# A change to a kernel

A Trainium2 kernel in raw Bass. Each change is traced through the code before it is run; then its result is given, and at the end why.

## The inputs

The reference program's inputs, by name, type and shape:

~~~text
x: float32 [1250, 512]
src: int32 [41250]
dst: int32 [41250]
L0_gnn_W1_rel: float32 [512, 512]
L0_gnn_b1: float32 [512]
L0_gnn_W1_root: float32 [512, 512]
L0_gnn_W2_rel: float32 [512, 512]
L0_gnn_b2: float32 [512]
L0_gnn_W2_root: float32 [512, 512]
L0_ffn_Wr: float32 [512, 8]
L0_ffn_W1: float32 [8, 512, 256]
L0_ffn_b1: float32 [8, 256]
L0_ffn_W2: float32 [8, 256, 512]
L0_ffn_b2: float32 [8, 512]
~~~

## The kernel

This version passes the check below. Parts that the changes do not touch are left out, as marked.

~~~python
import concourse.bass as bass
from concourse import mybir
from contextlib import ExitStack
F32, I32, BF16 = mybir.dt.float32, mybir.dt.int32, mybir.dt.bfloat16
ALU, ACT, AX = mybir.AluOpType, mybir.ActivationFunctionType, mybir.AxisListType
P = 128
N, E, D = 1250, 41250, 512
C = D // P
NX, F = 8, 256
FC = F // P
CAP = 512
NQ = -(-N // P)
NS = NQ * P
LIGHT = N - (NQ - 1) * P
SHADOW = P - LIGHT
DROWS = 125
DLEN = E // DROWS
SLOTS = 12
MAXR = 64
UNROLL = 4
AHEAD = 10
PEELED = 3 * UNROLL
MINR = PEELED + UNROLL + 1
RUN = MAXR + SLOTS + 4
ZERO = N
TROWS = N + 1 + P
BIG = 3.4028235e38
EPS = 1e-5
GROUP = 2
SUBS = SLOTS // GROUP
NW = NX // 2
LATE = 6
NPE = 4
SPANS = ((0, LIGHT), (P, NS))
SHIFTS = (27, 23, 19, 15, 11, 7, 3, 0)
NEWTON = 3
RSQRT = 4 + 2 * NEWTON
J = P // NX
NC = 10
CN = N // NC
KP = 2
TC = NC * KP
PAIRS = TC // 2
LCAP = 40
LW = MAXR + 8
LPAD = LCAP + 16
FIXED = 5
MINP = 2 * (FIXED + 1)
NEG = -3e38
PARTS = ((0, 112), (112, CN))
class Chain:
    def __init__(self, eng, sem):
        self.eng, self.sem, self.n = eng, sem, 0
    def do(self, ins):
        ins.then_inc(self.sem, 1)
        self.n += 1
        return self.n
    def link(self, ins):
        n = self.do(ins)
        self.eng.wait_ge(self.sem, n)
        return n
def build(nc, x, src, dst, w1_rel, b1, w1_root, w2_rel, b2, w2_root, wr, fw1, fb1, fw2, fb2, out):
    with ExitStack() as ctx:
        def sb(name, shape, dt=F32):
            return ctx.enter_context(nc.sbuf_tensor(name, shape, dt))
        def ps(name, shape, dt=F32):
            return ctx.enter_context(nc.psum_tensor(name, shape, dt))
        def sem(name):
            return ctx.enter_context(nc.semaphore(name))
        def dram(name, shape, dt=F32):
            return nc.dram_tensor(name, shape, dt, kind="Internal").ap()
        tab1 = dram("tab1", (N + 1, 2, D))
        tab2 = dram("tab2", (TROWS, 2, D))
        srcp = dram("srcp", (1, E + RUN), I32)
        dstf = dram("dstf", (DROWS, DLEN))
        recd = dram("recd", (N, 4), I32)
        rootd = dram("rootd", (NQ, P, D))
# ... lines 78 to 81 left out
        weights = sb("weights", [P, LATE * NX * D])
# ... lines 83 to 86 left out
        hot = weights[:, 4 * C * D:4 * C * D + NC * 3 * D // 2].bitcast(BF16).rearrange("p (c w d) -> p c w d", c=NC, w=3)
        idx1 = weights[:, 4 * C * D + NC * 3 * D // 2:4 * C * D + NX * C * F].bitcast(I32)
        accg = weights[:, LATE * NX * D - 2 * D:].rearrange("p (a d) -> p a d", a=2)
        late = weights[:, :].rearrange("p (b e d) -> p b e d", b=LATE, e=NX)
        HID = NX * FC * P
        mem = sb("mem", [P, SLOTS * D + NQ * 2 * D])
        rings = [mem[:, i:i + SLOTS * D].rearrange("p (a d) -> p a d", a=SLOTS) for i in (0, HID)]
        big = mem[:, SLOTS * D:]
        hT = mem[:, 0:HID].rearrange("p (e m) -> p e m", e=NX * FC)
        carry = sb("carry", [P, D])
        acc, agg = sb("acc", [P, 2, D]), sb("agg", [P, D])
# ... lines 98 to 100 left out
        idxf = sb("idxf", [P, NQ * MAXR + 2 * SLOTS], I32)
        early = mem[:, 0:3 * NQ * RUN].bitcast(I32)
        runs = early[:, 0:NQ * RUN].rearrange("p (q k) -> p q k", q=NQ)
        idxs = early[:, NQ * RUN:2 * NQ * RUN].rearrange("p (q k) -> p q k", q=NQ)
        within = mem[:, 2 * NQ * RUN:3 * NQ * RUN].rearrange("p (q k) -> p q k", q=NQ)
        lists = mem[:, 2400:2400 + NQ * LW].rearrange("p (q k) -> p q k", q=NQ)
        below = [mem[:, i:i + NQ * LW].rearrange("p (q k) -> p q k", q=NQ) for i in (3120, 3840)]
        tops = mem[:, 4560:4560 + NQ * NC * 8].rearrange("p (q c k) -> p q c k", q=NQ, c=NC)
        left = mem[:, 5360:5360 + NQ * LPAD].rearrange("p (q k) -> p q k", q=NQ)
        ldiff = mem[:, 3120:3120 + NQ * LPAD].rearrange("p (q k) -> p q k", q=NQ)
        tval, tloc = (mem[:, i:i + NQ * TC].rearrange("p (q k) -> p q k", q=NQ) for i in (3840, 4040))
        tsub = mem[:, 4240:4240 + NQ * TC].rearrange("p (q k) -> p q k", q=NQ)
        taken = mem[:, 3120:3120 + NQ * 24].rearrange("p (q k) -> p q k", q=NQ)
        tbits = mem[:, 3680:3680 + P].bitcast(BF16).rearrange("p (h m) -> p h m", h=2)
        ident, ones = sb("ident", [P, P]), sb("ones", [P, P])
        LT = sb("LT", [P, NS])
        slots1 = sb("slots1", [P, TC * P // 2])
        sel = [m[:, :].bitcast(BF16).rearrange("p (k m) -> p k m", k=TC) for m in (LT, slots1)]
        b2x = sb("b2x", [P, D])
        big_x = big[:, 0:NQ * D].rearrange("p (q d) -> p q d", q=NQ)
# ... lines 121 to 129 left out
        dg = mem[:, 0:2 * NPE * P].rearrange("p (u e m) -> p u e m", u=2, e=NPE)
        wst = mem[:, 3 * D:3 * D + 2 * P].rearrange("p (u m) -> p u m", u=2)
        row_t, row_j, row_d = (mem[:, HID + i * 3 * D:HID + i * 3 * D + NS] for i in range(3))
        residual = big[:, NQ * D:2 * NQ * D].rearrange("p (q d) -> p q d", q=NQ)
        wraw = weights[:, 8 * C * D:12 * C * D].rearrange("p (w c d) -> p w c d", w=4, c=C)
        dstA, dstB = LT[0:DROWS, 0:DLEN].bitcast(I32), LT[0:DROWS, DLEN:2 * DLEN]
        brow = sb("brow", [1, 2, D])
# ... lines 137 to 157 left out
        meta, meta1 = sb("meta", [1, 2 * NQ + 1], I32), sb("meta1", [1, 2 * NQ + 1], I32)
        evens, nvalid, base = sb("evens", [NQ, 1], I32), sb("nvalid", [P, NQ]), sb("base", [P, NC])
        fbk, fb2_ = sb("fbk", [P, NQ]), sb("fb2_", [P, NQ])
# ... lines 161 to 163 left out
        over, good, goodi = sb("over", [NQ, 2]), sb("good", [P, 1]), sb("goodi", [1, 1], I32)
        edges = mem[0:1, 5000:5000 + 2 * DLEN].bitcast(I32).rearrange("p (a l) -> p a l", a=2)
        ic = sb("ic", [P, SLOTS], I32)
        zrow = agg[0:1, :]
# ... lines 168 to 175 left out
        jji = sb("jji", [P, 1], I32)
# ... lines 177 to 180 left out
        pcol = sb("pcol", [P, 1])
# ... lines 182 to 188 left out
        pt0, pt1, pg = (prow[:, 512 * i:512 * i + 512] for i in range(3))
# ... lines 190 to 196 left out
        S = {n: sem("s_" + n) for n in names}
        s_gather = [sem(f"s_gather{j}") for j in range(SLOTS)]
        s_ic = [sem(f"s_ic{h}") for h in range(SUBS)]
        s_sel, s_hot = ([sem(f"{n}{u}") for u in range(2)] for n in ("s_sel", "s_hot"))
        s_rows = [sem(f"s_rows{q}") for q in range(NQ)]
        s_run = [sem(f"s_run{q}") for q in range(NQ)]
# ... lines 203 to 205 left out
        cv, ca, ct, cg = (Chain(e, sem(n)) for e, n in ((v, "c_vec"), (a, "c_act"), (t, "c_pe"), (g, "c_pool")))
        def after(eng, chain, n):
            eng.wait_ge(chain.sem, n)
# ... lines 209 to 228 left out
        def select(m, op, base, pat, mult, fill):
            return cg.do(g.affine_select(out=m, in_=m, compare_op=op, fill=fill, base=base, pattern=pat,
                                         channel_multiplier=mult))
# ... lines 232 to 241 left out
        n_ident = select(ident[:, :], ALU.not_equal, 0, [[-1, P]], 1, 1.0)
# ... lines 243 to 247 left out
        n_zrow = cg.do(g.memset(zrow[:, :], 0.0))
# ... lines 249 to 252 left out
                     allow_small_or_imprecise_dtypes=True))
        n_iota = cg.do(g.iota(jji[:, :], pattern=[[0, 1]], base=0, channel_multiplier=1))
        n_neg = cg.link(g.memset(negrow, NEG))
        n_hot0 = cg.do(g.memset(hot[96:P, :, :, :], 0.0))
        v.wait_ge(S["dst"], 16)
        n_dstB = cv.link(v.tensor_copy(dstB[:, :], dstA[:, :]))
        after(s, cv, n_dstB)
# ... lines 260 to 266 left out
        HQ = NQ // 2
# ... lines 268 to 291 left out
        for q in range(NQ):
            g.indirect_dma_start(big_rows[:, q, :], None, dstf,
                                 bass.IndirectOffsetOnAxis(rowi[:, q:q + 1], 0)).then_inc(s_rows[q], 16)
        for q in range(NQ):
            v.wait_ge(s_rows[q], 16)
            n2 = cv.link(v.tensor_scalar(junk[:, 0:DLEN], big_rows[:, q, :], node[:, q:q + 1], None, ALU.is_lt,
                                       ALU.add, accum_out=cnt[:, q:q + 1]))
# ... lines 299 to 309 left out
        def spread(col, diagf):
            return v.tensor_tensor(diagf.rearrange("p (q k) -> p q k", q=NQ),
                                   ident[:, :].unsqueeze(1).to_broadcast([P, NQ, P]),
                                   col.unsqueeze(2).to_broadcast([P, NQ, P]), ALU.mult)
        def row_on_all(col, diagf):
            after(t, cv, cv.do(spread(col, diagf)))
            return [ct.do(t.matmul(prow[:, i:i + 512], ones[:, :], diagf[:, i:i + 512], start=True, stop=True))
                    if i + 512 <= NS else
                    ct.do(t.matmul(prow[:, i:NS], ones[:, :], diagf[:, i:NS], start=True, stop=True))
                    for i in range(0, NS, 512)]
# ... lines 320 to 369 left out
        for lo, hi in PARTS:
            s.dma_start(tab1[0:N, 1, :].rearrange("(c p) d -> p c d", p=CN)[lo:hi], big_x[lo:hi, :, :])\
                .then_inc(S["tab"], 16)
        after(a, ca, n_norm)
        n_high = [ca.do(a.activation(hot[0:CN, c, 0, :], big_x[0:CN, c, :], ACT.Copy)) for c in range(NC)]
        after(a, cg, n_zrow)
        for tab in (tab1, tab2):
            for i in range(2):
                a.dma_start(tab[ZERO:ZERO + 1, i, :], zrow[:, :]).then_inc(S["tab"], 16)
        a.dma_start(srcp[0:1, E:E + RUN], zrow[:, 0:RUN].bitcast(I32)).then_inc(S["src"], 16)
        a.dma_start(rootd[0, 0:1, :], zrow[:, 0:D]).then_inc(S["hs"], 16)
        n_tab = 16 * 7
        ODALL = 16 + 32 * NQ
        t.wait_ge(S["w"], 64)
# ... lines 384 to 400 left out
        ca.do(a.activation(b1T[:, :], pt1[:, 0:NX * FC], ACT.Copy))
        n_wrx = ca.do(a.activation(wrx[:, :, :, :], wrs[:, :, :].unsqueeze(3).to_broadcast([P, C, NX, J]), ACT.Copy))
        n_wraw = ct.n
        v.wait_ge(S["recs"], 64)
        cv.do(v.tensor_copy(k0[:, :], k0i[:, :]))
        cv.do(v.tensor_copy(sdeg[:, :], recs[:, :, 2]))
        cv.do(v.tensor_copy(soff[:, :], recs[:, :, 1]))
# ... lines 408 to 418 left out
        after(g, cv, n)
        g.wait_ge(S["src"], 32)
        for q in range(NQ):
            g.indirect_dma_start(runs[:, q, :], None, srcp,
                                 bass.IndirectOffsetOnAxis(starti[:, q:q + 1], 1)).then_inc(s_run[q], 16)
        cv.do(v.memset(cap[:, 0:NQ - 1], -BIG))
        cv.link(v.tensor_scalar(k0s[:, :], shm[:, :], 2.0, -1.0, ALU.mult, ALU.add))
        cv.link(v.tensor_scalar(cap[:, NQ - 1:NQ], k0s[:, :], BIG, None, ALU.mult))
        after(v, cg, n_iota)
        cv.do(v.tensor_copy(pcol[:, :], jji[:, :]))
        cv.do(v.tensor_scalar(pos[:, :], sdeg[:, :], 0.0, None, ALU.is_gt))
        n_nodei = cv.do(v.tensor_copy(nodei[:, :], node[:, :]))
        cv.link(v.tensor_tensor(within[:, :, :], kio.unsqueeze(1).to_broadcast([P, NQ, RUN]),
                                scnt[:, :].unsqueeze(2).to_broadcast([P, NQ, RUN]), ALU.is_lt))
# ... lines 433 to 436 left out
        cv.link(v.tensor_tensor(nodef[:, 0:1], nodef[:, 0:1], k0s[:, :], ALU.add))
        n_nodeo = cv.do(v.tensor_copy(nodeo[:, :], nodef[:, :]))
        cv.do(v.memset(left[:, :, :], 0.0))
        for q in range(NQ):
            g.wait_ge(s_run[q], 16)
        for c in range(NC):
            after(g, ca, n_high[c])
            n = cg.do(g.tensor_tensor(residual[0:CN, c, :], big_x[0:CN, c, :], hot[0:CN, c, 0, :], ALU.subtract))
            after(a, cg, n)
            n_mid = ca.do(a.activation(hot[0:CN, c, 1, :], residual[0:CN, c, :], ACT.Copy))
        for c in range(NC):
            after(g, ca, n_mid - NC + 1 + c)
            n_low = cg.do(g.tensor_tensor(hot[0:CN, c, 2, :], residual[0:CN, c, :], hot[0:CN, c, 1, :], ALU.subtract))
        for lo, hi in ((0, HQ), (HQ, NQ)):
            for q in range(lo, hi):
                v.wait_ge(s_run[q], 16)
            n = cv.do(v.scalar_tensor_tensor(lists[:, lo:hi, :], runs[:, lo:hi, 0:LW], 1.0, within[:, lo:hi, 0:LW],
                                             ALU.add, ALU.mult))
# ... lines 455 to 501 left out
        def largest(it, n):
            for q in range(NQ):
                if n:
                    after(v, cv, n - NQ + 1 + q)
                m = cv.do(v.max(out=left[:, q, 8 * it:8 * it + 8], in_=lists[:, q, 0:MAXR]))
            return m
        def remove(it, n):
            for q in range(NQ):
                after(v, cv, n - NQ + 1 + q)
                m = cv.do(v.match_replace(out=lists[:, q, :], in_to_replace=left[:, q, 8 * it:8 * it + 8],
                                          in_values=lists[:, q, :], imm_value=0.0))
            return m
# ... lines 514 to 525 left out
        after(t, cv, n_nmax)
        ct.do(t.matmul(pl[0:1, 0:2 * NQ + 1], nmax[:, 0:1], tri[:, :], start=True, stop=True))
        n_starts = ct.do(t.matmul(pl[0:1, 32:32 + 2 * NQ + 1], nmax[:, 1:2], tri[:, :], start=True, stop=True))
        for h in range(2):
            n_tt = ct.do(t.transpose(pt0[0:NQ * TC // 2, h * P:h * P + P],
                                     tloc[:, h * NQ // 2:(h + 1) * NQ // 2, :].rearrange("p q k -> p (q k)"), ident[:, :]))
        after(a, ct, n_tt)
# ... lines 533 to 538 left out
        def selectors(q):
            a.dma_start(sel[q % 2].rearrange("p k m -> p (k m)"), ttd[q:q + 1, :].to_broadcast([P, TC * P]))\
                .then_inc(s_sel[q % 2], 16)
        a.wait_ge(S["bits"], 32)
        selectors(0)
        selectors(1)
        n = largest(1, n)
        after(v, ct, n_starts)
        cv.do(v.tensor_scalar(meta1[:, 0:NQ + 1], pl[0:1, 32:32 + NQ + 1], 0.5, None, ALU.mult))
        n_meta1 = cv.do(v.tensor_scalar(meta1[:, NQ + 1:], pl[0:1, 33 + NQ:33 + 2 * NQ], 0.5, -float(FIXED - 3),
                                        ALU.mult, ALU.add))
# ... lines 550 to 566 left out
                                       ALU.mult, ALU.subtract))
        cv.link(v.tensor_scalar(nvalid[:, :], fb2_[:, :], 2.0, 1.0, ALU.mult, ALU.add))
        cv.link(v.scalar_tensor_tensor(ldiff[:, :, :], left[:, :, :], 0.0, ldiff[:, :, :], ALU.is_gt, ALU.mult))
        starts1 = [v.value_load(meta1[0:1, q:q + 1], min_val=0, max_val=(NQ - 1) * LCAP // 2) * 2 for q in range(NQ)]
        for q in range(NQ):
            n_idx1 = cv.link(v.tensor_scalar(idx1[:, bass.ds(starts1[q], LPAD)], ldiff[:, q, :], good[:, :],
                                             nvalid[:, q:q + 1], ALU.mult, ALU.add))
        starts = [v.value_load(meta[0:1, q:q + 1], min_val=0, max_val=(NQ - 1) * MAXR) for q in range(NQ)]
        bc = fb2_[:, :].unsqueeze(2).to_broadcast([P, NQ, RUN])
        cv.link(v.tensor_tensor(idxs[:, :, :], runs[:, :, :], bc, ALU.subtract))
        cv.link(v.tensor_tensor(idxs[:, :, :], idxs[:, :, :], within[:, :, :], ALU.mult))
        cv.link(v.tensor_scalar(idxs[:, :, :], idxs[:, :, :], good[:, :], None, ALU.mult))
        for q in range(NQ):
            n_idxf = cv.link(v.tensor_scalar(idxf[:, bass.ds(starts[q], RUN)], idxs[:, q, :], 2.0,
                                             nvalid[:, q:q + 1], ALU.mult, ALU.add))
        after(g, cg, n_low)
        g.wait_ge(S["tab"], n_tab)
        after(g, cv, n_nodei)
        for q in range(NQ):
            g.indirect_dma_start(big_xs2[:, q, :], None, tab1.rearrange("n a d -> n (a d)"),
                                 bass.IndirectOffsetOnAxis(nodei[:, q:q + 1], 0)).then_inc(S["xs"], 16)
        v.wait_ge(S["tab"], n_tab)
        v.wait_ge(S["src"], 32)
        v.wait_ge(S["hs"], 16)
        cv.link(v.memset(carry[:, :], -BIG))
        after(s, cg, n_b2x)
        s.dma_start(b2x[0:P:J, :], fb2).then_inc(S["od"], 16)
        after(t, ca, ca.n)
        after(t, cv, n_meta)
        after(t, cg, n_low)
        t.wait_ge(S["neg"], 16)
        v.wait_ge(S["bits"], 32)
        v.sem_inc(S["done"], SLOTS)
        a.wait_ge(S["xs"], 16 * NQ)
        for l in range(2):
            last_l = l == 1
            if l == 1:
                a.wait_ge(S["xsd"], 16 * NQ)
                a.wait_ge(S["hs"], 16 * NQ + 16)
                a.wait_ge(S["sc"], 16 * NQ)
                a.wait_ge(S["general"], 2)
# ... lines 608 to 636 left out
            def load_indices(i, h):
                s.dma_start(ic[:, h * GROUP:(h + 1) * GROUP], lists_l[:, bass.ds((i * SUBS + h) * GROUP, GROUP)])\
                    .then_inc(s_ic[h], 16)
            after(s, cv, n_idxf)
            for h in range(SUBS):
                if l:
                    s.wait_ge(s_ic[h], ((c1 + (SUBS - 1 - h)) // SUBS + 1) * 16)
                load_indices(0, h)
            if l:
                s.wait_ge(S["pairs"], NQ * PAIRS)
                for e in range(NX):
                    s.dma_start(w1s[:, e, :, :], fw1[e, :, :].rearrange("(c p) f -> p c f", p=P)).then_inc(S["fw"], 16)
                s.wait_ge(S["fin"], NQ)
                s.dma_start(w2s[:, NX - 1, :, :], fw2[NX - 1, :, :].rearrange("(c p) f -> p c f", p=P))\
                    .then_inc(S["fw"], 16)
            def landed(i, h):
                before = (c1 + (SUBS - 1 - h)) // SUBS if l else 0
                for j in range(h * GROUP, (h + 1) * GROUP):
                    s.wait_ge(s_gather[j], (before + i + 1) * 16)
                    s.sem_inc(S["ready"], 1)
                load_indices(i + 1, h)
# ... lines 658 to 665 left out
            g.wait_ge(S["general"], l + 1)
            table = (tab1, tab2)[l].rearrange("n a d -> (n a) d")
            if l == 0:
                after(g, cv, n_idxf)
            else:
                g.wait_ge(S["xsd"], 16 * NQ)
                g.wait_ge(S["tab2"], 16 * NQ)
                g.wait_ge(S["x2s"], 16)
            if l == 0:
# ... lines 675 to 679 left out
            def gathers(i, h):
                before = (r1g + (SUBS - 1 - h)) // SUBS if l else 0
                g.wait_ge(S["done"], base + (i * SUBS + h) * GROUP + GROUP)
                g.sem_inc(S["apart_g"], 1)
                g.wait_ge(s_ic[h], (before + i + (l + 1)) * 16)
                g.sem_inc(S["apart_g"], 1)
                for j in range(h * GROUP, (h + 1) * GROUP):
                    g.indirect_dma_start(rings[l][:, j, :], None, table,
                                         bass.IndirectOffsetOnAxis(ic[:, j:j + 1], 0)).then_inc(s_gather[j], 16)
# ... lines 689 to 711 left out
                    v.sem_inc(S["apart_v"], 1)
# ... lines 713 to 726 left out
            def pe_pair(q, j):
                v.wait_ge(S["pairs"], q * PAIRS + (j + 1))
                if j:
                    v.wait_ge(S["pa"], q * PAIRS + j)
                    v.tensor_tensor(acc[:, :, :], acc[:, :, :], pp[j % 2][:, :, :], ALU.max).then_inc(S["pa"], 1)
                else:
                    v.tensor_copy(acc[:, :, :], pp[0][:, :, :]).then_inc(S["pa"], 1)
            def pool_pair(r, first=None):
                v.wait_ge(S["ready"], r * 2 + 2)
                v.wait_ge(S["done"], r * 2 + SLOTS)
                pair = rings[0].rearrange("p (h a) d -> p h a d", a=2)[:, bass.ds(r % SUBS, 1), :, :]\
                    .rearrange("p h a d -> p (h a) d")
                if first is None:
                    v.tensor_tensor(accg, accg, pair, ALU.max).then_inc(S["done"], 2)
                else:
                    v.scalar_tensor_tensor(accg, carry[:, :].unsqueeze(1).to_broadcast([P, 2, D]), first, pair,
                                           ALU.min, ALU.max).then_inc(S["done"], 2)
            def select_slots(q, u):
                v.wait_ge(s_sel[u], q // 2 * 16 + 16)
                v.sem_inc(S["apart_v"], 1)
                v.tensor_scalar(sel[u], sel[u], pcol[:, :], None, ALU.is_equal).then_inc(s_hot[u], 1)
            def vec_tile_1(q, u):
                first, last = isinstance(q, int) and q == 0, isinstance(q, int) and q == NQ - 1
                if isinstance(q, int):
                    lo = v.value_load(meta1[0:1, q:q + 1], min_val=0, max_val=(NQ - 1) * LCAP // 2)
                    m = v.value_load(meta1[0:1, NQ + 1 + q:NQ + 2 + q], min_val=MINP // 2 - 2, max_val=LCAP // 2 - 2)
                    col = cap[:, q:q + 1]
                else:
                    lo = v.value_load(meta1[0:1, bass.ds(q, 1)], min_val=0, max_val=(NQ - 1) * LCAP // 2)
                    m = v.value_load(meta1[0:1, bass.ds(NQ + 1 + q, 1)], min_val=MINP // 2 - 2, max_val=LCAP // 2 - 2)
                    col = cap[:, bass.ds(q, 1)]
                if not first:
                    v.wait_ge(S["fin"], q)
                    v.sem_inc(S["apart_v"], 1)
                pool_pair(lo, col)
                pe_pair(q, 0)
                pe_pair(q, 1)
                pool_pair(lo + 1)
                pe_pair(q, 2)
                pe_pair(q, 3)
                pool_pair(lo + 2)
                pe_pair(q, 4)
                if not last:
                    select_slots(q + 1, 1 - u)
                with v.Fori(3, m) as i:
                    pool_pair(lo + i)
                pe_pair(q, 5)
                pool_pair(lo + m)
                pe_pair(q, 6)
                pe_pair(q, 7)
                pool_pair(lo + m + 1)
                pe_pair(q, 8)
                pe_pair(q, 9)
                v.wait_ge(S["done"], (lo + m) * 2 + (SLOTS + 4))
                v.sem_inc(S["apart_v"], 1)
                v.wait_ge(S["pa"], q * PAIRS + PAIRS)
                v.sem_inc(S["apart_v"], 1)
                v.tensor_tensor(acc[:, :, :], acc[:, :, :], accg, ALU.max).then_inc(S["merge"], 1)
                v.wait_ge(S["merge"], 2 * q + 1)
                if not first:
                    v.wait_ge(S["aT"], q)
                v.tensor_tensor(acc[:, 0, :], acc[:, 0, :], acc[:, 1, :], ALU.max).then_inc(S["merge"], 1)
                v.wait_ge(S["merge"], 2 * q + 2)
                v.sem_inc(S["apart_v"], 1)
                v.tensor_scalar(agg[:, :], acc[:, 0, :], BIG, None, ALU.is_le).then_inc(S["gd"], 1)
                v.wait_ge(S["gd"], q + 1)
                v.scalar_tensor_tensor(agg[:, :], acc[:, 0, :], BIG, agg[:, :], ALU.min, ALU.mult).then_inc(S["fin"], 1)
                if first:
                    v.wait_ge(S["fin"], 1)
                    cv.link(v.tensor_copy(carry[:, :], agg[:, :]))
            def one_round(r, side=0, alternating=True):
                v.wait_ge(S["ready"], r8v + r + 1)
                v.wait_ge(S["done"], r8v + r + (SLOTS - 1 if alternating else SLOTS))
                v.tensor_tensor(acc[:, side, :], acc[:, side, :], rings[l][:, bass.ds(r % SLOTS, 1), :].rearrange("p a d -> p (a d)"),
                                ALU.max).then_inc(S["done"], 1)
            def rounds(lo, m, first=0):
                with v.Fori(first // UNROLL, m // UNROLL) as i:
                    for u in range(UNROLL):
                        one_round(lo + i * UNROLL + u, u % 2)
                with v.Fori(0, m % UNROLL + 1) as i:
                    one_round(lo + m // UNROLL * UNROLL + i, alternating=False)
# ... lines 808 to 822 left out
                v.sem_inc(S["apart_v"], 1)
                v.bn_aggr(mv2[:, :], st2[:, :]).then_inc(S["bn"], 1)
            def normalize(q):
                v.wait_ge(S["bn"], 2 * q + 2)
                v.sem_inc(S["apart_v"], 1)
                done = 0
                for ins in rsqrt_steps(rs2, mv2[:, 1:2], rva, rvb):
                    ins.then_inc(S["rc"], 1)
                    done += 1
                    v.wait_ge(S["rc"], q * RSQRT + done)
                v.tensor_scalar(xin[:, :], x2t[:, :], mv2[:, 0:1], rs2[:, 0:1], ALU.subtract, ALU.mult)\
                    .then_inc(S["xn"], 1)
            def vec_tile(q):
# ... lines 836 to 847 left out
                v.sem_inc(S["apart_v"], 1)
# ... lines 849 to 859 left out
                v.wait_ge(S["aT"], k + q)
                v.tensor_tensor(acc[:, 0, :], acc[:, 0, :], acc[:, 1, :], ALU.max).then_inc(S["init"], 1)
                v.wait_ge(S["init"], 3 * q + 3)
                v.sem_inc(S["apart_v"], 1)
                v.tensor_scalar(agg[:, :], acc[:, 0, :], BIG, None, ALU.is_le).then_inc(S["gd"], 1)
                v.wait_ge(S["gd"], k + q + 1)
                v.scalar_tensor_tensor(agg[:, :], acc[:, 0, :], BIG, agg[:, :], ALU.min, ALU.mult).then_inc(S["fin"], 1)
                v.wait_ge(S["fin"], k + q + 1)
                if first:
                    cv.link(v.tensor_copy(carry[:, :], agg[:, :]))
            if l == 0:
                select_slots(0, 0)
                vec_tile_1(0, 0)
                with v.Fori(0, NQ // 2 - 1) as i:
                    for u in range(2):
                        vec_tile_1(i * 2 + (1 + u), 1 - u)
                vec_tile_1(NQ - 1, 1)
            else:
                v.wait_ge(S["fin"], NQ)
                vec_tile(0)
                with v.Fori(1, NQ) as q:
# ... lines 881 to 896 left out
            def four(dst_bank, in_, event):
                for c in range(C):
                    ins = t.transpose(dst_bank[:, c * P:c * P + P], in_[:, c * P:c * P + P], ident[:, :])
                ins.then_inc(S[event], 1)
            def root_product(q):
                t.wait_ge(S["rin"], q + 1)
                four(pt0, xin, "rT")
                t.wait_ge(S["rTe"], q + 1)
                t.matmul(pg, ones[0:1, :], brow[0:1, 0, :], start=True, stop=False)
                for c in range(C):
                    t.matmul(pg, rootT[:, c, :], wroot[0][:, c, :], start=False, stop=False)
            def neighbours(q):
                t.wait_ge(S["fin"], l * NQ + (q + 1))
                four(pt1, agg, "aT")
            def neighbours_product(q):
                k = l * NQ
                t.wait_ge(S["aTe"], k + (q + 1))
                if l:
                    t.wait_ge(S["h2"], q)
                for c in range(C):
                    ins = t.matmul(pg, aggT[:, c, :], wrel[l][:, c, :], start=l == 1 and c == 0, stop=c == C - 1)
                ins.then_inc(S["gn"], 1)
            def next_root(q):
                t.wait_ge(S["h"], q * 2 + 2)
                four(pt1, hst, "hT")
            def next_root_product(q):
                t.wait_ge(S["hTe"], q + 1)
                t.matmul(pl[:, :], ones[0:1, :], brow[0:1, 1, :], start=True, stop=False)
                for c in range(C):
                    ins = t.matmul(pl[:, :], xnT[:, c, :], wroot[1][:, c, :], start=False, stop=c == C - 1)
                ins.then_inc(S["rp"], 1)
# ... lines 928 to 935 left out
                def up(w):
                    if w >= 2:
                        t.wait_ge(S["ge"], q * NW + (w - 1))
                    for b in range(2 * FC):
                        e, f = 2 * w + b // FC, b % FC
                        for c in range(C):
                            ins = t.matmul(ph[w % 2][:, b * P:b * P + P], w1s[:, e, c, f * P:f * P + P],
                                           xnT[:, c, :], start=c == 0, stop=c == C - 1)
                    ins.then_inc(S["hb"], 1)
                def down(w):
                    t.wait_ge(S["ge"], q * NW + (w + 1))
                    for e in range(2 * w, 2 * w + 2):
                        if e >= 2:
                            t.wait_ge(S["oe"], q * NX + (e - 1))
                        for f in range(FC):
                            ins = t.matmul(po[e % 2][:, :], hT[:, e * FC + f, :], w2s[:, e, f, :],
                                           start=f == 0, stop=f == FC - 1)
                        ins.then_inc(S["ob"], 1)
# ... lines 954 to 960 left out
            if l == 0:
                def pairs(q, u, js):
                    for j in js:
                        if j == 0:
                            t.wait_ge(s_hot[u], q // 2 + 1)
                        if j > 1 or not isinstance(q, int) or q:
                            t.wait_ge(S["pa"], q * PAIRS + (j - 1))
                        for k in range(KP):
                            for w in range(3):
                                ins = t.matmul(pp[j % 2][:, k, :], sel[u][:, j * KP + k, :], hot[:, j, w, :],
                                               start=w == 0, stop=w == 2)
                        ins.then_inc(S["pairs"], 1)
                def pe_tile(q, u):
                    pairs(q, u, (0, 1))
                    root_product(q - 1)
                    pairs(q, u, (2,))
                    neighbours(q - 1)
                    pairs(q, u, (3, 4))
                    neighbours_product(q - 1)
                    pairs(q, u, (5, 6))
                    next_root(q - 1)
                    pairs(q, u, (7, 8))
                    next_root_product(q - 1)
                    pairs(q, u, (9,))
                pairs(0, 0, range(PAIRS))
                with t.Fori(0, NQ // 2 - 1) as i:
                    for u in range(2):
# ... lines 988 to 996 left out
                def neighbours_product_0():
                    t.wait_ge(S["fin"], NQ + 1)
                    four(pt1, agg, "aT")
                    t.wait_ge(S["aTe"], NQ + 1)
                    for c in range(C):
                        ins = t.matmul(pg, aggT[:, c, :], wrel[1][:, c, :], start=c == 0, stop=c == C - 1)
                    ins.then_inc(S["gn"], 1)
# ... lines 1004 to 1010 left out
            def background(q):
                a.dma_start(xsd[bass.ds(q, 1), :, :].rearrange("a p d -> (a p) d"),
                            big_xs[:, bass.ds(q, 1), 0, :].rearrange("p a d -> p (a d)")).then_inc(S["xsd"], 16)
                a.dma_start(tab2[bass.ds(q * (N // NQ), N // NQ), 0, :], x[bass.ds(q * (N // NQ), N // NQ), :])\
                    .then_inc(S["tab2"], 16)
            def next_selectors(q, u):
                a.wait_ge(S["pairs"], q * PAIRS + PAIRS)
                a.dma_start(sel[u].rearrange("p k m -> p (k m)"), ttd[bass.ds(q + 2, 1), :].to_broadcast([P, TC * P]))\
                    .then_inc(s_sel[u], 16)
            def expert_weights(e):
                a.dma_start(w2s[:, bass.ds(e, 1), :, :].rearrange("p a c f -> p (a c) f"),
                            fw2[bass.ds(e, 1), :, :].rearrange("a (c p) f -> p (a c) f", p=P)).then_inc(S["fw"], 16)
            def act_tile_1(q):
                a.activation(xin[:, :], big_xs[:, bass.ds(q, 1), 1, :].rearrange("p a d -> p (a d)"), ACT.Copy)\
                    .then_inc(S["rin"], 1)
                a.wait_ge(S["rT"], q + 1)
                a.activation(rootT[:, :, :].rearrange("p c m -> p (c m)"), pt0, ACT.Copy).then_inc(S["rTe"], 1)
                a.wait_ge(S["aT"], q + 1)
                a.activation(aggT[:, :, :].rearrange("p c m -> p (c m)"), pt1, ACT.Copy).then_inc(S["aTe"], 1)
                a.wait_ge(S["gn"], q + 1)
                a.activation(hst[:, :], pg, ACT.Relu).then_inc(S["h"], 1)
                a.activation(big_xs[:, bass.ds(q, 1), 1, :].rearrange("p a d -> p (a d)"), pg, ACT.Relu)\
                    .then_inc(S["h"], 1)
                a.wait_ge(S["hT"], q + 1)
                a.activation(xnT[:, :, :].rearrange("p c m -> p (c m)"), pt1, ACT.Copy).then_inc(S["hTe"], 1)
                a.wait_ge(S["rp"], q + 1)
                a.wait_ge(S["hs"], 16 * q + 16)
                a.activation(x2t[:, :], pl[:, :], ACT.Copy).then_inc(S["r2"], 1)
                a.wait_ge(S["r2"], q + 1)
                a.dma_start(rootd[bass.ds(q, 1), :, :].rearrange("a p d -> (a p) d"), x2t[:, :]).then_inc(S["hs"], 16)
            def load_ahead(q):
                for m, d in ((xload, xsd), (rload, rootd)):
                    if isinstance(q, int):
                        a.dma_start(m[:, q % 2, :], d[q, :, :]).then_inc(S["xl"], 16)
                    else:
                        a.dma_start(m[:, bass.ds(q % 2, 1), :].rearrange("p u d -> p (u d)"),
                                    d[bass.ds(q, 1), :, :].rearrange("a p d -> (a p) d")).then_inc(S["xl"], 16)
            def evacuate_agg(q):
                a.wait_ge(S["aT"], NQ + q + 1)
                a.activation(aggT[:, :, :].rearrange("p c m -> p (c m)"), pt1, ACT.Copy).then_inc(S["aTe"], 1)
# ... lines 1051 to 1064 left out
                def gelus(w):
                    a.wait_ge(S["hb"], q * NW + (w + 1))
                    for b in range(2 * FC):
                        ef = 2 * w * FC + b
                        ins = a.activation(hT[:, ef, :], ph[w % 2][:, b * P:b * P + P], ACT.Gelu, bias=b1T[:, ef:ef + 1])
                    ins.then_inc(S["ge"], 1)
# ... lines 1071 to 1092 left out
            if l == 0:
# ... lines 1094 to 1097 left out
                with a.Fori(0, 3) as i:
                    for u in range(2):
                        next_selectors(i * 2 + u, u)
                        background(i * 2 + u)
                        act_tile_1(i * 2 + u)
                        expert_weights(i * 2 + u)
                next_selectors(6, 0)
                background(6)
                act_tile_1(6)
                expert_weights(6)
                next_selectors(7, 1)
                background(7)
                act_tile_1(7)
                with a.Fori(NX, NQ) as q:
                    background(q)
                    act_tile_1(q)
# ... lines 1114 to 1135 left out
        def digits(row, thr, atleast):
            cv.link(v.tensor_scalar(row_t, row, thr, None, ALU.is_ge, ALU.add, accum_out=cn[:, :]))
            cv.link(v.transpose(t32[:, :], cn[:, :].to_broadcast([P, 32])))
            cv.link(v.scalar_tensor_tensor(c32[:, :], t32[:, :], atleast, same[:, :], ALU.is_ge, ALU.mult,
                                           accum_out=dgt[:, :]))
# ... lines 1141 to 1171 left out
        UQ = NQ // 2
        def load(q):
            s.dma_start(late[:, q % LATE, :, :].rearrange("p e d -> p (e d)"),
                        yd[q, :, :, :].rearrange("p e d -> p (e d)")).then_inc(s_yl[q % LATE], 16)
# ... lines 1176 to 1195 left out
        def loaded(q):
            s.wait_ge(s_yl[q % LATE], 16 * (q // LATE + 1))
            s.sem_inc(S["y"], 1)
# ... lines 1199 to 1241 left out
                v.sem_inc(S["apart_v"], 1)
# ... lines 1243 to 1250 left out
NAMES = ["x", "src", "dst", "L0_gnn_W1_rel", "L0_gnn_b1", "L0_gnn_W1_root", "L0_gnn_W2_rel", "L0_gnn_b2",
         "L0_gnn_W2_root", "L0_ffn_Wr", "L0_ffn_W1", "L0_ffn_b1", "L0_ffn_W2", "L0_ffn_b2"]
def kernel(**inputs):
# ... lines 1254 to 1258 left out
    for name in NAMES:
        a = np.ascontiguousarray(inputs[name])
        arrays[f"in_{name}"] = a
        args.append(nc.dram_tensor(f"in_{name}", a.shape, mybir.dt.from_np(a.dtype), kind="ExternalInput").ap())
    out = nc.dram_tensor("out_0", (N, D), F32, kind="ExternalOutput").ap()
# ... lines 1264 to 1266 left out
~~~

## The check

Each version is built for the chip and then run in the instruction-level simulator with its race detector on. The run must end, and the outputs must be finite and agree with the reference within bounds. A version can fail by a data race, a semaphore race, a deadlock, NaN or inf, wrong values, a read of memory that it has not written, or a refusal by the build. The simulator fills memory that was never written with NaN and refuses most reads of bytes that still belong to an earlier tile. The race detector takes semaphore waits and drains, with what follows from them, as order. Queue order serves between TensorE's matmuls and transposes, except in the row-tile case below; on another engine it does not order a compute instruction's write after an earlier compute instruction's read, whatever the distance. It also counts as data races, when nothing orders them, two engines on one PSUM bank and 32-partition quadrant, reads included; two matmuls from different row tiles of one tiling mode into one bank and quadrant; and two Pool instructions in which different Q7 cores both read or both write the same 16 partitions, the cores being counted from each operand's start partition. A wait on an engine's compute instruction covers its earlier compute instructions. Most reads of SBUF or PSUM bytes last written under another tensor's name are refused, padding included.

## Change 1, to the kernel above

~~~diff
--- before.py
+++ after.py
@@ -113,6 +113,7 @@
         taken = mem[:, 3120:3120 + NQ * 24].rearrange("p (q k) -> p q k", q=NQ)
         tbits = mem[:, 3680:3680 + P].bitcast(BF16).rearrange("p (h m) -> p h m", h=2)
         ident, ones = sb("ident", [P, P]), sb("ones", [P, P])
+        nident, npcol = sb("nident", [P, P], BF16), sb("npcol", [P, 1])
         LT = sb("LT", [P, NS])
         slots1 = sb("slots1", [P, TC * P // 2])
         sel = [m[:, :].bitcast(BF16).rearrange("p (k m) -> p k m", k=TC) for m in (LT, slots1)]
@@ -130,7 +131,6 @@
         dg = mem[:, 0:2 * NPE * P].rearrange("p (u e m) -> p u e m", u=2, e=NPE)
         wst = mem[:, 3 * D:3 * D + 2 * P].rearrange("p (u m) -> p u m", u=2)
         row_t, row_j, row_d = (mem[:, HID + i * 3 * D:HID + i * 3 * D + NS] for i in range(3))
-        residual = big[:, NQ * D:2 * NQ * D].rearrange("p (q d) -> p q d", q=NQ)
         wraw = weights[:, 8 * C * D:12 * C * D].rearrange("p (w c d) -> p w c d", w=4, c=C)
         dstA, dstB = LT[0:DROWS, 0:DLEN].bitcast(I32), LT[0:DROWS, DLEN:2 * DLEN]
         brow = sb("brow", [1, 2, D])
@@ -253,7 +253,14 @@
                      allow_small_or_imprecise_dtypes=True))
         n_iota = cg.do(g.iota(jji[:, :], pattern=[[0, 1]], base=0, channel_multiplier=1))
         n_neg = cg.link(g.memset(negrow, NEG))
-        n_hot0 = cg.do(g.memset(hot[96:P, :, :, :], 0.0))
+        after(a, cg, n_zrow)
+        for tab in (tab1, tab2):
+            for i in range(2):
+                a.dma_start(tab[ZERO:ZERO + 1, i, :], zrow[:, :]).then_inc(S["tab"], 16)
+        a.dma_start(srcp[0:1, E:E + RUN], zrow[:, 0:RUN].bitcast(I32)).then_inc(S["src"], 16)
+        a.dma_start(rootd[0, 0:1, :], zrow[:, 0:D]).then_inc(S["hs"], 16)
+        after(a, cg, n_ident)
+        n_nident = ca.do(a.activation(nident[:, :], ident[:, :], ACT.Copy, scale=-1.0))
         v.wait_ge(S["dst"], 16)
         n_dstB = cv.link(v.tensor_copy(dstB[:, :], dstA[:, :]))
         after(s, cv, n_dstB)
@@ -292,6 +299,8 @@
         for q in range(NQ):
             g.indirect_dma_start(big_rows[:, q, :], None, dstf,
                                  bass.IndirectOffsetOnAxis(rowi[:, q:q + 1], 0)).then_inc(s_rows[q], 16)
+        after(g, cg, cg.n)
+        n_hot0 = cg.do(g.memset(hot[96:P, :, :, :], 0.0))
         for q in range(NQ):
             v.wait_ge(s_rows[q], 16)
             n2 = cv.link(v.tensor_scalar(junk[:, 0:DLEN], big_rows[:, q, :], node[:, q:q + 1], None, ALU.is_lt,
@@ -372,12 +381,6 @@
                 .then_inc(S["tab"], 16)
         after(a, ca, n_norm)
         n_high = [ca.do(a.activation(hot[0:CN, c, 0, :], big_x[0:CN, c, :], ACT.Copy)) for c in range(NC)]
-        after(a, cg, n_zrow)
-        for tab in (tab1, tab2):
-            for i in range(2):
-                a.dma_start(tab[ZERO:ZERO + 1, i, :], zrow[:, :]).then_inc(S["tab"], 16)
-        a.dma_start(srcp[0:1, E:E + RUN], zrow[:, 0:RUN].bitcast(I32)).then_inc(S["src"], 16)
-        a.dma_start(rootd[0, 0:1, :], zrow[:, 0:D]).then_inc(S["hs"], 16)
         n_tab = 16 * 7
         ODALL = 16 + 32 * NQ
         t.wait_ge(S["w"], 64)
@@ -401,6 +404,31 @@
         ca.do(a.activation(b1T[:, :], pt1[:, 0:NX * FC], ACT.Copy))
         n_wrx = ca.do(a.activation(wrx[:, :, :, :], wrs[:, :, :].unsqueeze(3).to_broadcast([P, C, NX, J]), ACT.Copy))
         n_wraw = ct.n
+        after(t, ca, n_wrx)
+        after(t, ca, n_nident)
+        n_low = {}
+        def middle(c):
+            b = (pt0, pt1, pg)[c % 3]
+            if c >= 3:
+                after(t, ca, n_low[c - 3])
+            after(t, ca, n_high[c])
+            ct.do(t.matmul(b[0:CN, :], ident[0:CN, 0:CN], big_x[0:CN, c, :], start=True, stop=False))
+            after(a, ct, ct.do(t.matmul(b[0:CN, :], nident[0:CN, 0:CN], hot[0:CN, c, 0, :], start=False, stop=True)))
+            n_mid[c] = ca.do(a.activation(hot[0:CN, c, 1, :], b[0:CN, :], ACT.Copy))
+        def low(c):
+            b = (pt0, pt1, pg)[c % 3]
+            after(t, ca, n_mid[c])
+            ct.do(t.matmul(b[0:CN, :], ident[0:CN, 0:CN], big_x[0:CN, c, :], start=True, stop=False))
+            ct.do(t.matmul(b[0:CN, :], nident[0:CN, 0:CN], hot[0:CN, c, 0, :], start=False, stop=False))
+            after(a, ct, ct.do(t.matmul(b[0:CN, :], nident[0:CN, 0:CN], hot[0:CN, c, 1, :], start=False, stop=True)))
+            n_low[c] = ca.do(a.activation(hot[0:CN, c, 2, :], b[0:CN, :], ACT.Copy))
+        n_mid = {}
+        middle(0)
+        middle(1)
+        for c in range(NC):
+            low(c)
+            if c + 2 < NC:
+                middle(c + 2)
         v.wait_ge(S["recs"], 64)
         cv.do(v.tensor_copy(k0[:, :], k0i[:, :]))
         cv.do(v.tensor_copy(sdeg[:, :], recs[:, :, 2]))
@@ -426,6 +454,7 @@
         cv.link(v.tensor_scalar(cap[:, NQ - 1:NQ], k0s[:, :], BIG, None, ALU.mult))
         after(v, cg, n_iota)
         cv.do(v.tensor_copy(pcol[:, :], jji[:, :]))
+        n_npcol = cv.do(v.tensor_scalar(npcol[:, :], jji[:, :], -1.0, None, ALU.mult))
         cv.do(v.tensor_scalar(pos[:, :], sdeg[:, :], 0.0, None, ALU.is_gt))
         n_nodei = cv.do(v.tensor_copy(nodei[:, :], node[:, :]))
         cv.link(v.tensor_tensor(within[:, :, :], kio.unsqueeze(1).to_broadcast([P, NQ, RUN]),
@@ -437,16 +466,6 @@
         cv.link(v.tensor_tensor(nodef[:, 0:1], nodef[:, 0:1], k0s[:, :], ALU.add))
         n_nodeo = cv.do(v.tensor_copy(nodeo[:, :], nodef[:, :]))
         cv.do(v.memset(left[:, :, :], 0.0))
-        for q in range(NQ):
-            g.wait_ge(s_run[q], 16)
-        for c in range(NC):
-            after(g, ca, n_high[c])
-            n = cg.do(g.tensor_tensor(residual[0:CN, c, :], big_x[0:CN, c, :], hot[0:CN, c, 0, :], ALU.subtract))
-            after(a, cg, n)
-            n_mid = ca.do(a.activation(hot[0:CN, c, 1, :], residual[0:CN, c, :], ACT.Copy))
-        for c in range(NC):
-            after(g, ca, n_mid - NC + 1 + c)
-            n_low = cg.do(g.tensor_tensor(hot[0:CN, c, 2, :], residual[0:CN, c, :], hot[0:CN, c, 1, :], ALU.subtract))
         for lo, hi in ((0, HQ), (HQ, NQ)):
             for q in range(lo, hi):
                 v.wait_ge(s_run[q], 16)
@@ -526,6 +545,7 @@
         after(t, cv, n_nmax)
         ct.do(t.matmul(pl[0:1, 0:2 * NQ + 1], nmax[:, 0:1], tri[:, :], start=True, stop=True))
         n_starts = ct.do(t.matmul(pl[0:1, 32:32 + 2 * NQ + 1], nmax[:, 1:2], tri[:, :], start=True, stop=True))
+        after(t, ca, n_low[NC - 1])
         for h in range(2):
             n_tt = ct.do(t.transpose(pt0[0:NQ * TC // 2, h * P:h * P + P],
                                      tloc[:, h * NQ // 2:(h + 1) * NQ // 2, :].rearrange("p q k -> p (q k)"), ident[:, :]))
@@ -539,6 +559,11 @@
         def selectors(q):
             a.dma_start(sel[q % 2].rearrange("p k m -> p (k m)"), ttd[q:q + 1, :].to_broadcast([P, TC * P]))\
                 .then_inc(s_sel[q % 2], 16)
+        def one_hot(q, u):
+            a.wait_ge(s_sel[u], q // 2 * 16 + 16)
+            a.activation(sel[u], sel[u], ACT.Abs, bias=npcol[:, :]).then_inc(s_hot[u], 1)
+            a.wait_ge(s_hot[u], q // 2 * 2 + 1)
+            a.activation(sel[u], sel[u], ACT.Relu, bias=ones[:, 0:1], scale=-1.0).then_inc(s_hot[u], 1)
         a.wait_ge(S["bits"], 32)
         selectors(0)
         selectors(1)
@@ -567,19 +592,27 @@
                                        ALU.mult, ALU.subtract))
         cv.link(v.tensor_scalar(nvalid[:, :], fb2_[:, :], 2.0, 1.0, ALU.mult, ALU.add))
         cv.link(v.scalar_tensor_tensor(ldiff[:, :, :], left[:, :, :], 0.0, ldiff[:, :, :], ALU.is_gt, ALU.mult))
-        starts1 = [v.value_load(meta1[0:1, q:q + 1], min_val=0, max_val=(NQ - 1) * LCAP // 2) * 2 for q in range(NQ)]
-        for q in range(NQ):
-            n_idx1 = cv.link(v.tensor_scalar(idx1[:, bass.ds(starts1[q], LPAD)], ldiff[:, q, :], good[:, :],
-                                             nvalid[:, q:q + 1], ALU.mult, ALU.add))
-        starts = [v.value_load(meta[0:1, q:q + 1], min_val=0, max_val=(NQ - 1) * MAXR) for q in range(NQ)]
+        n_lists = cv.do(v.tensor_scalar(fbk[:, 0:1], good[:, :], 2.0, None, ALU.mult))
         bc = fb2_[:, :].unsqueeze(2).to_broadcast([P, NQ, RUN])
         cv.link(v.tensor_tensor(idxs[:, :, :], runs[:, :, :], bc, ALU.subtract))
-        cv.link(v.tensor_tensor(idxs[:, :, :], idxs[:, :, :], within[:, :, :], ALU.mult))
-        cv.link(v.tensor_scalar(idxs[:, :, :], idxs[:, :, :], good[:, :], None, ALU.mult))
+        n_full = cv.do(v.tensor_tensor(idxs[:, :, :], idxs[:, :, :], within[:, :, :], ALU.mult))
+        after(a, cv, n_meta1)
+        starts1 = [a.value_load(meta1[0:1, q:q + 1], min_val=0, max_val=(NQ - 1) * LCAP // 2) * 2 for q in range(NQ)]
+        after(a, cv, n_npcol)
+        one_hot(0, 0)
+        after(a, cv, n_lists)
         for q in range(NQ):
-            n_idxf = cv.link(v.tensor_scalar(idxf[:, bass.ds(starts[q], RUN)], idxs[:, q, :], 2.0,
-                                             nvalid[:, q:q + 1], ALU.mult, ALU.add))
-        after(g, cg, n_low)
+            n_idx1 = ca.do(a.activation(idx1[:, bass.ds(starts1[q], LPAD)], ldiff[:, q, :], ACT.Identity,
+                                        bias=nvalid[:, q:q + 1], scale=good[:, :]))
+            after(a, ca, n_idx1)
+        one_hot(1, 1)
+        after(a, cv, n_full)
+        starts = [a.value_load(meta[0:1, q:q + 1], min_val=0, max_val=(NQ - 1) * MAXR) for q in range(NQ)]
+        for q in range(NQ):
+            n_idxf = ca.do(a.activation(idxf[:, bass.ds(starts[q], RUN)], idxs[:, q, :], ACT.Identity,
+                                        bias=nvalid[:, q:q + 1], scale=fbk[:, 0:1]))
+            after(a, ca, n_idxf)
+        after(g, ct, ct.n)
         g.wait_ge(S["tab"], n_tab)
         after(g, cv, n_nodei)
         for q in range(NQ):
@@ -593,7 +626,7 @@
         s.dma_start(b2x[0:P:J, :], fb2).then_inc(S["od"], 16)
         after(t, ca, ca.n)
         after(t, cv, n_meta)
-        after(t, cg, n_low)
+        after(t, ca, n_low[NC - 1])
         t.wait_ge(S["neg"], 16)
         v.wait_ge(S["bits"], 32)
         v.sem_inc(S["done"], SLOTS)
@@ -637,7 +670,7 @@
             def load_indices(i, h):
                 s.dma_start(ic[:, h * GROUP:(h + 1) * GROUP], lists_l[:, bass.ds((i * SUBS + h) * GROUP, GROUP)])\
                     .then_inc(s_ic[h], 16)
-            after(s, cv, n_idxf)
+            after(s, ca, n_idxf if l else n_idx1)
             for h in range(SUBS):
                 if l:
                     s.wait_ge(s_ic[h], ((c1 + (SUBS - 1 - h)) // SUBS + 1) * 16)
@@ -666,7 +699,7 @@
             g.wait_ge(S["general"], l + 1)
             table = (tab1, tab2)[l].rearrange("n a d -> (n a) d")
             if l == 0:
-                after(g, cv, n_idxf)
+                after(g, ca, n_idx1)
             else:
                 g.wait_ge(S["xsd"], 16 * NQ)
                 g.wait_ge(S["tab2"], 16 * NQ)
@@ -741,10 +774,6 @@
                 else:
                     v.scalar_tensor_tensor(accg, carry[:, :].unsqueeze(1).to_broadcast([P, 2, D]), first, pair,
                                            ALU.min, ALU.max).then_inc(S["done"], 2)
-            def select_slots(q, u):
-                v.wait_ge(s_sel[u], q // 2 * 16 + 16)
-                v.sem_inc(S["apart_v"], 1)
-                v.tensor_scalar(sel[u], sel[u], pcol[:, :], None, ALU.is_equal).then_inc(s_hot[u], 1)
             def vec_tile_1(q, u):
                 first, last = isinstance(q, int) and q == 0, isinstance(q, int) and q == NQ - 1
                 if isinstance(q, int):
@@ -766,8 +795,6 @@
                 pe_pair(q, 3)
                 pool_pair(lo + 2)
                 pe_pair(q, 4)
-                if not last:
-                    select_slots(q + 1, 1 - u)
                 with v.Fori(3, m) as i:
                     pool_pair(lo + i)
                 pe_pair(q, 5)
@@ -782,15 +809,10 @@
                 v.wait_ge(S["pa"], q * PAIRS + PAIRS)
                 v.sem_inc(S["apart_v"], 1)
                 v.tensor_tensor(acc[:, :, :], acc[:, :, :], accg, ALU.max).then_inc(S["merge"], 1)
-                v.wait_ge(S["merge"], 2 * q + 1)
+                v.wait_ge(S["merge"], q + 1)
                 if not first:
                     v.wait_ge(S["aT"], q)
-                v.tensor_tensor(acc[:, 0, :], acc[:, 0, :], acc[:, 1, :], ALU.max).then_inc(S["merge"], 1)
-                v.wait_ge(S["merge"], 2 * q + 2)
-                v.sem_inc(S["apart_v"], 1)
-                v.tensor_scalar(agg[:, :], acc[:, 0, :], BIG, None, ALU.is_le).then_inc(S["gd"], 1)
-                v.wait_ge(S["gd"], q + 1)
-                v.scalar_tensor_tensor(agg[:, :], acc[:, 0, :], BIG, agg[:, :], ALU.min, ALU.mult).then_inc(S["fin"], 1)
+                v.tensor_tensor(agg[:, :], acc[:, 0, :], acc[:, 1, :], ALU.max).then_inc(S["fin"], 1)
                 if first:
                     v.wait_ge(S["fin"], 1)
                     cv.link(v.tensor_copy(carry[:, :], agg[:, :]))
@@ -862,13 +884,12 @@
                 v.wait_ge(S["init"], 3 * q + 3)
                 v.sem_inc(S["apart_v"], 1)
                 v.tensor_scalar(agg[:, :], acc[:, 0, :], BIG, None, ALU.is_le).then_inc(S["gd"], 1)
-                v.wait_ge(S["gd"], k + q + 1)
+                v.wait_ge(S["gd"], q + 1)
                 v.scalar_tensor_tensor(agg[:, :], acc[:, 0, :], BIG, agg[:, :], ALU.min, ALU.mult).then_inc(S["fin"], 1)
                 v.wait_ge(S["fin"], k + q + 1)
                 if first:
                     cv.link(v.tensor_copy(carry[:, :], agg[:, :]))
             if l == 0:
-                select_slots(0, 0)
                 vec_tile_1(0, 0)
                 with v.Fori(0, NQ // 2 - 1) as i:
                     for u in range(2):
@@ -962,7 +983,7 @@
                 def pairs(q, u, js):
                     for j in js:
                         if j == 0:
-                            t.wait_ge(s_hot[u], q // 2 + 1)
+                            t.wait_ge(s_hot[u], q // 2 * 2 + 2)
                         if j > 1 or not isinstance(q, int) or q:
                             t.wait_ge(S["pa"], q * PAIRS + (j - 1))
                         for k in range(KP):
@@ -979,9 +1000,8 @@
                     neighbours_product(q - 1)
                     pairs(q, u, (5, 6))
                     next_root(q - 1)
-                    pairs(q, u, (7, 8))
+                    pairs(q, u, (7, 8, 9))
                     next_root_product(q - 1)
-                    pairs(q, u, (9,))
                 pairs(0, 0, range(PAIRS))
                 with t.Fori(0, NQ // 2 - 1) as i:
                     for u in range(2):
@@ -1020,13 +1040,15 @@
             def expert_weights(e):
                 a.dma_start(w2s[:, bass.ds(e, 1), :, :].rearrange("p a c f -> p (a c) f"),
                             fw2[bass.ds(e, 1), :, :].rearrange("a (c p) f -> p (a c) f", p=P)).then_inc(S["fw"], 16)
-            def act_tile_1(q):
+            def act_tile_1(q, u=None):
                 a.activation(xin[:, :], big_xs[:, bass.ds(q, 1), 1, :].rearrange("p a d -> p (a d)"), ACT.Copy)\
                     .then_inc(S["rin"], 1)
                 a.wait_ge(S["rT"], q + 1)
                 a.activation(rootT[:, :, :].rearrange("p c m -> p (c m)"), pt0, ACT.Copy).then_inc(S["rTe"], 1)
                 a.wait_ge(S["aT"], q + 1)
                 a.activation(aggT[:, :, :].rearrange("p c m -> p (c m)"), pt1, ACT.Copy).then_inc(S["aTe"], 1)
+                if u is not None:
+                    one_hot(q + 2, u)
                 a.wait_ge(S["gn"], q + 1)
                 a.activation(hst[:, :], pg, ACT.Relu).then_inc(S["h"], 1)
                 a.activation(big_xs[:, bass.ds(q, 1), 1, :].rearrange("p a d -> p (a d)"), pg, ACT.Relu)\
@@ -1099,15 +1121,15 @@
                     for u in range(2):
                         next_selectors(i * 2 + u, u)
                         background(i * 2 + u)
-                        act_tile_1(i * 2 + u)
+                        act_tile_1(i * 2 + u, u)
                         expert_weights(i * 2 + u)
                 next_selectors(6, 0)
                 background(6)
-                act_tile_1(6)
+                act_tile_1(6, 0)
                 expert_weights(6)
                 next_selectors(7, 1)
                 background(7)
-                act_tile_1(7)
+                act_tile_1(7, 1)
                 with a.Fori(NX, NQ) as q:
                     background(q)
                     act_tile_1(q)
~~~

### Trace

1. The hunks in order.
 - New SBUF tiles `nident` (BF16) and `npcol`; `residual` goes.
 - The zero-row DMAs on `zrow` (`S["tab"]`, `S["src"]`, `S["hs"]`) move up. ACT makes `nident`, and the `n_hot0` memset moves behind the row gathers.
 - `middle`/`low` split x into three bf16 parts through PE in `pt0`, `pt1`, `pg`; the Pool subtracts and Pool's `s_run` waits go.
 - The `n_tt` transposes wait on `n_low[NC - 1]`.
 - `one_hot` on ACT replaces `select_slots` on Vector, and `s_hot` steps by 2.
 - `idx1` and `idxf` are written by ACT, with `fbk[:, 0:1]` as the doubled `good`.
 - Pool and SP wait on `n_idx1` (SP on `n_idxf` for l=1).
 - `vec_tile_1` forms `agg` with one max; `merge` and `gd` counts change. `pe_tile` moves pair 9, and `act_tile_1` takes `u`.

2. Does the moved zero-row DMA read a ready row? `after(a, cg, n_zrow)` precedes it. `zrow` is row 0 of `agg`, first overwritten in `vec_tile_1`. Before that Vector waits `S["tab"]` at 16·7, `S["src"]` at 32 and `S["hs"]` at 16, so all its readers have landed. Uses of `S["src"]` in left-out lines cannot be seen.

3. The `hot` memset covers partitions 96..127, and ACT later writes 0..124, so the overlap 96..124 needs memset first. No printed line before `n_high` waits on it; lines 320 to 369, where such a wait may stand, are left out. The base had the same dependence, and the memset still precedes those lines in program order.

4. PE split, by hand. c=0 uses `pt0`: PE waits `n_high[0]`, does ident·x (fp32) with start, then nident·high (bf16) with stop. ACT waits for that, then writes `hot[..., 1, :]`. c=1 does the same in `pt1`. `low(0)` waits `n_mid[0]`, so ACT's read of `pt0` is over before `start=True` rewrites it. `middle(2)` takes `pg`. `middle(3)` takes `pt0` after `n_low[0]`; `middle(9)` takes `pt0` after `n_low[6]`. Each `start=True` clears the bank's bits, and only one group is open per bank. The output is 125 × 512 fp32, exactly one bank. Each operand pair has one dtype family, and off-diagonal products are zero, so x − high comes out correctly. `n_tt` writes `pt0` after `n_low[9]`. Earlier use of `pt1` by `b1T` is closed by `after(t, ca, n_wrx)`.

5. Is `big_x` free when `big_xs2` is gathered over it? `after(g, ct, ct.n)` covers the last `low` matmul. That chain also covers ACT's `n_high` reads through PE's waits, and `S["tab"]` covers the table DMAs.

6. `one_hot` values: `Abs(sel − p)` then `Relu(1 − that)` gives 1 exactly on equality; small integers are exact in bf16. The second activation waits `s_hot[u] >= q // 2 * 2 + 1`. Trips: q=0 takes the count to 2 and PE waits 2; q=2 takes it to 4 and PE waits 4; q=8 to 10, PE waits 10. `next_selectors(q)` rewrites `sel[u]` after `S["pairs"]` reaches 10q+10, so PE has finished with it. `npcol` is covered by `n_npcol`. All of tiles 2 to 9 are served by q=0..7.

7. Deadlock by the new place of `one_hot(q + 2, u)`? ACT has already given `aTe` q+1 before it. Its only foreign wait is the selector DMA, issued earlier in the same tile. PE needs `h` for `next_root`, which ACT supplies after `gn`. Pair 9 before `next_root_product` needs only `pa`, supplied by Vector independently. No cycle.

8. `vec_tile_1`: `merge` rises once per tile, and the wait is q+1. The write of `agg` follows `S["aT"] >= q`, so the transposes of the former `agg` are done. The next tile's write of `acc` and `accg` stands behind `S["fin"] >= q`. The dropped clamp only altered values above BIG, and the gathered or selected values are finite. In layer 2 `gd` starts from zero, and q+1 matches the printed increments; part of `vec_tile` is left out.

9. `idx1`: `ldiff`, `nvalid` and `good` are complete at `n_lists`, because each earlier writer was linked. `starts1` stands behind `n_meta1`. The overlapping pads are ordered by `after(a, ca, n_idx1)`. ScalarE takes per-partition scale and bias pointers in SBUF, so this is legal.

10. `idxf`: ACT waits `n_full`, then reads `idxs` ten times, after `one_hot(1, 1)`. The bytes: `early` begins at word 0 of `mem`, RUN = 64+12+4 = 80, so `idxs` is words 800..1599. `rings[0]` also begins at word 0, with 512 words per slot. Slot 1 is 512..1023, slot 2 is 1024..1535, slot 3 is 1536..2047. So layer-0 gathers into slots 1, 2 and 3 overwrite `idxs`.

11. What holds those gathers until ACT has read `idxs`? Previously Vector wrote `idxf` with `cv.link`, and Pool had `after(g, cv, n_idxf)`. Vector's `v.sem_inc(S["done"], SLOTS)` also came after those links. Now Pool has `after(g, ca, n_idx1)`, which ends before `one_hot(1, 1)` and the ten `idxf` activations.
 - `S["done"]` is given by Vector after `carry`; its printed waits are `tab`, `src`, `hs` and `bits`, none of which follows the `idxf` reads.
 - `s_ic[0]` comes from SP after `n_idx1` at l=0.
 - The `big_xs2` gathers wait on PE's `ct.n` and on `n_nodei`, neither behind `n_idxf`.
 - PE has `after(t, ca, ca.n)`, which does cover `n_idxf`, but no printed Pool wait in this path comes from PE after it.
 - `S["general"] >= 1` remains, and its incrementer is left out. At l=1 ACT waits for 2 of it, so it looks like a signal from another engine; nothing printed ties it to the `idxf` reads.

12. `runs` has the same overlap (words 0..799, slots 0 and 1), but Vector's linked `carry` memset before `v.sem_inc` proves its read done. `ldiff` (3120..3679, slots 6 and 7) is covered by `n_idx1`. Only ACT's reads of `idxs` stay open.

13. Weighing: the PE split, `one_hot` and the merged max close. The printed lines leave gathers of half 0 (slots 0, 1) and half 1 (slots 2, 3) unordered with ACT's reads at words 800..1599. A detector that takes only waits as order would report this write-after-read whatever the timing. An increment of `S["general"]` behind PE or ACT is one thing that could close it. The forecast is a data race on `mem` between the layer-0 indirect gathers and the `idxf` activations.

Verdict before the run: it fails with a data race (chance of passing: 35 in 100).

### Result

The version failed with a data race.

~~~text
RaceCondition: Single-core race (core 0)
READ(mem) without proper synchronization with prior op WRITE(mem) that updates s_gather1 to 16, but this READ only waited on s_gather1 >= 0. The prior op is SDMA packets on SWDGE queue 0 (qPoolDynamic) engines 0,1,2,3,4,5,6,7,8,9,10,11,12,13,14,15 (#41 on engine 0).
Prior Instruction I-1930 :  PL DMACopy out=[dt.float32@mem_set+512:[[16384, 128], [1, 512]]] in=[dt.float32@tab1_set:[[512, 2502], [1, 512]], dt.int32@ic_set+1:[[12, 128], [1, 1]], R[Pool_last_index_1928]] queue=qPoolDynamic mode=Copy oob_is_err=True cce_op=AluOpType.bypass single_packet=False ant_dge_precooked=False  update:S[s_gather1]+=16
Current Instruction I-1492 : ACT Activation out=[dt.int32@idxf_set:R[Activation_tmp_1490][[664, 128], [1, 80]]] in=[dt.int32@mem_set+800:[[16384, 128], [1, 80]], dt.float32@nvalid_set:[[10, 128], [1, 1]], dt.float32@fbk_set:[[10, 128], [1, 1]], 0] func=ActivationFunctionType.Identity  update:S[c_act]++1
~~~

## Trying a fix

Steps 10 and 11 found this: I-1930 is the layer-0 gather into slot 1 (`mem_set+512`, `s_gather1`), and I-1492 is ACT's `idxf` read at `mem_set+800`. Pool's layer-0 wait must cover `n_idxf`; SP reads only `idx1` and may keep `n_idx1`.

~~~diff
--- before.py
+++ after.py
@@ -700,5 +700,5 @@
             table = (tab1, tab2)[l].rearrange("n a d -> (n a) d")
             if l == 0:
-                after(g, ca, n_idx1)
+                after(g, ca, n_idxf)
             else:
                 g.wait_ge(S["xsd"], 16 * NQ)
~~~

Pool now issues every layer-0 ring gather behind all ten ACT reads of `idxs`, so slots 1 to 3 are free. ACT's chain up to `n_idxf` waits on selector DMAs and Vector's `n_full`, neither of which needs a ring gather, so no cycle appears. No count or space changes. A second fault hidden in the unrun later tiles, such as `merge`, `gd` or left-out lines, is the main risk. Chance of passing: 80 in 100.

The patched version passed the check.

The run confirms that Pool's wait on `n_idxf` orders the layer-0 gathers behind ACT's ten reads of `idxs`, and that no second fault shows in the check; the patched version was not run on a chip. It cures the fault. It gives up the overlap of those gathers with `one_hot(1, 1)` and the `idxf` activations, though slot 0 and slots 4 to 11 share no word with `idxs`. "SP reads only `idx1`" holds at most for layer 0 and guesses at the left-out `lists_l`.

## Why change 1 failed

The rule that decides is the check's: between two queues only semaphore waits and drains, with what follows from them, are order. Before the change Vector both read `idxs` and wrote `idxf`, and `after(g, cv, n_idxf)` together with the later `v.sem_inc(S["done"], SLOTS)` kept the gathers back.

The Trainium skill's architecture overview says likewise that engines synchronize only through semaphores, so a chip could read gathered rows as list entries and build bad indices. That is not run.

The trace in hindsight. The trace's forecast was right. Step 10 found the overlap and step 11 decided it by listing the printed waits before the layer-0 gathers and finding none tied to the ACT reads. The word ranges in steps 10 and 12 hold when recounted.

Step 3 rested on left-out lines for the order of the `hot` memset before `n_high`, and step 8 on a partly left-out `vec_tile`. Step 11 left open who increments `S["general"]`; the message settles that it did not order this pair. The trace named no second fault, and the patched version passed with every other hunk of the change in place.

To carry over. When reads of a scratch view move to another engine, or a later wait is relaxed to an earlier result, compute which later writes, by DMA or by an engine, alias that view and check that each is still ordered after those reads.
